# A change to a kernel

A Trainium2 kernel in Tile. Each change is traced through the code before it is run; then its result is given, and at the end why.

## The inputs

From the reference program:

~~~python
kernel_name = 'mk_decoder_postln_d1_seqx_r8_1fca56'
~~~

The reference program's inputs, by name, type and shape:

~~~text
x: float32 [32, 64, 512]
ctx_4096: float32 [32, 64, 512]
L0_attn_freqs_cos: float32 [1, 64]
L0_attn_freqs_sin: float32 [1, 64]
L0_attn_wq: float32 [4096, 512]
L0_attn_wk: float32 [1024, 512]
L0_attn_wv: float32 [1024, 512]
L0_attn_wo: float32 [512, 4096]
L0_attn_k_cache: float32 [128, 32, 8, 128]
L0_attn_v_cache: float32 [128, 32, 8, 128]
L0_attn_block_idx: int32 [16]
L0_xattn_Wq: float32 [512, 4096]
L0_xattn_bq: float32 [4096]
L0_xattn_Wkv: float32 [512, 2048]
L0_xattn_bkv: float32 [2048]
L0_xattn_Wo: float32 [4096, 512]
L0_xattn_bo: float32 [512]
L0_ffn_W: float32 [512, 512]
L0_ffn_b: float32 [512]
L0_ffn_A: float32 [8, 512, 16]
L0_ffn_B: float32 [8, 16, 512]
L0_ffn_p_scores: float32 [8]
~~~

## The kernel

This version passes the check below. Parts that the changes do not touch are left out, as marked.

~~~python
import math
from contextlib import ExitStack
import concourse.bass as bass
import concourse.tile as tile
from concourse import mybir
from concourse.masks import make_identity
from concourse._compat import with_exitstack
F32 = mybir.dt.float32
I32 = mybir.dt.int32
AF = mybir.ActivationFunctionType
ALU = mybir.AluOpType
AX = mybir.AxisListType
# ... lines 13 to 15 left out
NH, NKV, HD = 32, 8, 128
REP = NH // NKV
NT = 2048
SEQ = 64
TB = 512
NTB = NT // TB
TPB = TB // P
# ... lines 23 to 31 left out
MOVES = (
# ... lines 33 to 74 left out
):
# ... lines 76 to 85 left out
    bk = const.tile([P, NKV], F32, name="bk")
    bv = const.tile([P, NKV], F32, name="bv")
    acc = [act.tile([P, TPB, DIM], F32, tag=f"acc{b}", name=f"acc{b}") for b in range(NTB)]
# ... lines 89 to 118 left out
    def transpose_block(tb, name, tags):
        for j in range(TPB):
# ... lines 121 to 134 left out
    def layernorm_parts(tb, name, by_act=False):
        a = acc[tb]
        rstd = small.tile([P, TPB], F32, tag="rstd", name=f"rstd_{name}_{tb}")
        mv = small.tile([P, TPB, 2], F32, tag="mv", name=f"mv_{name}_{tb}")
# ... lines 139 to 145 left out
        def stats():
            for j in range(TPB):
                tile_stats(j)
            deviation()
        def scale():
            nc.vector.reciprocal(rstd, rstd)
            for j in range(TPB):
# ... lines 153 to 156 left out
        shift = small.tile([P, TPB], F32, tag="shift", name=f"shift_{name}_{tb}")
# ... lines 158 to 165 left out
        if by_act:
            return (
                [*(lambda j=j: tile_stats(j) for j in range(TPB)), deviation],
                [head, *(lambda j=j: piece(j) for j in range(TPB))],
# ... lines 170 to 289 left out
    class Queries(Product):
        def __init__(self, left, right, qT, name, tags, bias=None):
# ... lines 292 to 295 left out
            self.early = False
# ... lines 297 to 305 left out
        def step(self, i):
# ... lines 307 to 322 left out
            elif i == 7:
                y = self.mul("y", 7)
                k = c[1, 1] if self.early else c[1, 0]
# ... lines 326 to 329 left out
            elif i == 5 and self.early:
# ... lines 331 to 340 left out
    RIGHT = {1: 0, 5: 1, 2: 2, 3: 3, 7: 4, 6: 5, 4: 6}
# ... lines 342 to 382 left out
    class DeepQueries:
# ... lines 384 to 391 left out
        def step(self, s, i):
# ... lines 393 to 399 left out
            for j in range(len(js)):
                nc.tensor.matmul(
                    o[:, j, :], self.left[s][:, j, LEFT[i], :], self.right[s][:, j, RIGHT[i], :],
# ... lines 403 to 524 left out
    kv_all = [[dram.tile([P, 2, 2, HF], F32, name=f"kv{g}_{tb}") for tb in range(NTB)]
              for g in range(NKV)]
    KV_ORDER = (1, 6, 5, 7, 2, 4, 3)
    def kv_left_parts(gp, pre):
# ... lines 529 to 531 left out
        for dst, (k, m) in ((w[1], (0, 0)), (w[2], (1, 0)), (w[4], (1, 1)), (s21, (0, 1))):
            for i in range(2):
                c0 = (i * NKV + 2 * gp + m) * HD
# ... lines 535 to 558 left out
    with ExitStack() as ph:
# ... lines 560 to 592 left out
        nc.vector.tensor_scalar(off, off, float(NKV), None, ALU.mult)
# ... lines 594 to 596 left out
        nc.vector.tensor_scalar(row_f, blk_f, float(BLOCK * NKV), off, ALU.mult, ALU.add)
# ... lines 598 to 600 left out
        def load_group(g, queue=nc.scalar):
            ws = []
            for tag, src in (("wk", wkT), ("wv", wvT)):
# ... lines 604 to 609 left out
                else:
                    spread.append(load)
# ... lines 612 to 665 left out
                )
            nc.scalar.activation(
                kTs[g].rearrange("p (s b k) -> p s b k", s=2, k=SQ)[:, :, SHARED, :],
                pk.rearrange("p (s k) -> p s k", s=2), AF.Copy, scale=nrm2,
            )
            nc.scalar.copy(vs[g][:, NKT, :], pv)
        def cached_keys(g, tag="po1"):
            kr = kr_cur.pop(g)
            pt = bank([P, NKT, P], f"pkt{g}", tag)
            for t in range(NKT):
                nc.tensor.transpose(pt[:, t, :], kr[:, t, :], ident)
            dst = kTs[g].rearrange("p (s b k) -> p s b k", s=2, k=SQ)
            for r0, b0 in ((0, 0), (2, SHARED + 1)):
                nc.scalar.activation(
                    dst[:, :, b0 : b0 + NKT, :],
                    pt[:, :, r0 * SQ : (r0 + 2) * SQ].rearrange("p t (s k) -> p s t k", s=2),
                    AF.Copy, scale=SCALE,
                )
        units = [(g, tb, h) for g in range(NKV) for tb in range(NTB) for h in range(REP)]
        qTs, Ts, pTs, oTs, pos, ps_ = {}, {}, {}, {}, {}, {}
        def query_block(n, i):
            q, h = qTs[n // REP], units[n][2]
            if n < PLAIN * REP:
                return q[:, h, i * P : (i + 1) * P]
            return deep_view(q)[:, HOMES[h % 2, i % 2], 2 * (h // 2) + i // 2, :]
        def scores(n, i):
            scores_first(n, i)
            scores_last(n, i)
        def scores_first(n, i, between=None):
            g, tb, h = units[n]
            u = f"{g}_{tb}_{h}_{i}"
            s = sc.tile([P, 2, 512], F32, tag="sc", name=f"s{u}")
            for a in range(2):
                nc.tensor.matmul(
                    s[:, a, :HALF], query_block(n, i),
                    kTs[g][:, a * HALF : (a + 1) * HALF], start=True, stop=True,
                )
            if i and (n, i - 1) in unscaled:
                scale(n, i - 1)
            nmax = small.tile([P, 1], F32, tag="nmax", name=f"nmax{u}")
            nc.vector.tensor_reduce(nmax, s[:, :, :HALF], AX.XY, ALU.max, negate=True)
            run_some(late, len(late))
            if between:
                between()
            p = sb.tile([P, NKEY], F32, tag="p", name=f"p{u}", bufs=3)
            den = small.tile([P, 1], F32, tag="den", name=f"den{u}")
            nc.scalar.activation(
                p.rearrange("q (a k) -> q a k", a=2), s[:, :, :HALF], AF.Exp,
                bias=nmax, accum_out=den,
            )
            if i == 0:
                Ts[n] = sb.tile([P, NBK, TPB, SQ], F32, tag="T", name=f"T{g}_{tb}_{h}")
                flush()
            else:
                turn(n, i - 1)
            ps_[n, i] = p, den
        def scores_last(n, i):
            if delayed(n) and i < TPB - 1:
                unscaled.add((n, i))
            else:
                scale(n, i)
        unscaled = set()
# ... lines 728 to 739 stand in the diff
            ps_[n, i] = p
            if i == TPB - 1:
                turn(n, i)
        def turn(n, i):
            nc.vector.transpose(
                Ts[n][:, :, i, :], ps_.pop((n, i)).rearrange("q (b k) -> q b k", k=SQ)
            )
        def move(n, ranges=range(NQD), queue=nc.sync):
            if n // 2 not in pTs:
                pTs[n // 2] = sb.tile([P, NQD, NPC, P], F32, tag="pT", name=f"pT{n // 2}")
            for r in ranges:
                b0, nb, c0 = MOVES[n % 2][r]
                for a in range(NQD):
                    queue.dma_start(
                        out=pTs[n // 2][r * SQ : (r + 1) * SQ, a, c0 : c0 + nb, :],
                        in_=Ts[n][a * SQ : (a + 1) * SQ, b0 : b0 + nb, :, :].rearrange(
                            "p b t k -> p b (t k)"
                        ),
                    )
        def weighted(n, rows, v, chunk, **marks):
            nc.tensor.matmul(
                pos[n].rearrange("d (a q) -> d a q", a=NQD), vs[units[n][0]][rows, v, :],
                pTs[n // 2][rows, :, chunk, :], skip_group_check=True, **marks,
            )
        def values(n, c0, c1):
            g, tb, h = units[n]
            if c0 == 0:
                pos[n] = bank([P, TB], f"po{g}_{tb}_{h}", f"po{n % 2}")
            for c in range(c0, c1):
                chunk = c if n % 2 == 0 else SHARED + 1 + c
                weighted(n, slice(0, P), c, chunk, start=(c == 0), stop=False)
        def shared_values(n):
            for i in range(2):
                rows = slice(i * SEQ, (i + 1) * SEQ)
                weighted(n - 1 + i, rows, NKT, SHARED, start=False, stop=True)
            b = n // REP
            g, tb, h = units[n]
            o = big.tile([P, 2, TB], F32, tag=f"oT{h // 2}", name=f"oT{g}_{tb}_{h // 2}")
            oTs.setdefault(b, []).append(o)
            for i in range(2):
                nc.scalar.copy(
                    o[:, i, :].rearrange("d (t a k) -> d a t k", t=TPB, a=NQD),
                    pos.pop(n - 1 + i).rearrange("d (a t k) -> d a t k", a=NQD, t=TPB),
                )
            del pTs[n // 2]
            if h == REP - 1:
                left = output_sums(oTs.pop(b), f"so{g}_{tb}")
                pjs[b] = Projection(left, wo_cur[g], tb, f"w{g}_{tb}", {k: "w" for k in "xyz"})
        wq_cur, wo_cur, tok, qrs, pjs, reads = {}, {}, {}, {}, {}, []
        wo_next = {}
        ORDER = (1, 2, 6, 7, 4, 5, 3)
        W_ORDER = (1, 2, 5, 3, 6, 7, 4)
        N = len(units)
        NB = N // REP
        PER = NTB * REP
        def columns(g):
            return slice(g * REP * HD, (g + 1) * REP * HD)
        def start_queries(b, tags):
            g, tb, _ = units[b * REP]
            qTs[b] = big.tile([P, REP, TB], F32, tag="qT", name=f"qT{g}_{tb}", bufs=2)
            qrs[b] = Queries(wq_cur[g], tok.pop(b), qTs[b], f"q{g}_{tb}", tags)
        def q_step(n):
            b = n // REP + 1
            if b < NB:
                if b not in qrs:
                    start_queries(b, {"x": "q", "y": "w" if b == 1 else "q", "z": "q"})
                    qrs[b].todo = list((1, 2, 6, 5, 7, 3, 4) if b == 1 else ORDER)
                    qrs[b].early = b == 1
                i = qrs[b].todo.pop(0)
                qrs[b].step(i)
                reads.append(qrs[b].read)
                if i in (5, 7) and not qrs[b].early and not {5, 7} & set(qrs[b].todo):
                    reads.append(qrs[b].corner)
        def w_step(b):
            if not 0 <= b < NB:
                return
            pj = pjs[b]
            if not hasattr(pj, "todo"):
                pj.todo = list(W_ORDER)
            i = pj.todo.pop(0)
            pj.step(i)
            reads.append(pj.read)
# ... lines 822 to 830 stand in the diff
            if not pj.todo:
                del pjs[b]
        def flush():
            while reads:
                reads.pop(0)()
        PLAIN = 2 * NTB + 1
        late, spread = [], []
        HOMES = {(1, 0): 0, (0, 0): 1, (0, 1): 2, (1, 1): 3}
        SELF_ORDER = (1, 6, 7, 4, 5, 3, 2)
        flat = "p a b c -> p (a b c)"
        wdeep = (
            wqs.rearrange(flat).rearrange("p (j i n) -> p j i n", j=4, i=7),
            rooms.rearrange(flat)[:, : 21 * P].rearrange("p (j i n) -> p j i n", j=3, i=7),
        )
        spares = [
            rooms.rearrange(flat)[:, (21 + 4 * i) * P : (25 + 4 * i) * P].rearrange("p (i n) -> p i n", i=4) for i in range(2)
        ]
        tq = tqp.tile([P, 7, 4, P], F32, name="tq")
        tq_all = [dram.tile([P, 7, 7, P], F32, name=f"tq{tb}") for tb in range(NTB)]
        dself = txs.rearrange(flat).rearrange("p (j k n) -> p j k n", j=4, k=4)
        def deep_view(q):
            return q.rearrange("p h t -> p (h t)").rearrange("p (v k n) -> p v k n", v=4, k=4)
        def run_some(todo, count):
            for _ in range(min(count, len(todo))):
                todo.pop(0)()
        def outer_sums(todo, p, left):
            add = ALU.add
            def tt(*args):
                todo.append(lambda: nc.gpsimd.tensor_tensor(*args))
            if left:
                tt(p[4], p[0], p[1], sub)
                tt(p[1], p[1], p[3], add)
                tt(p[5], p[1], p[0], sub)
            else:
                tt(p[4], p[3], p[1], sub)
                tt(p[1], p[1], p[0], sub)
                tt(p[5], p[3], p[1], sub)
            tt(p[6], p[2], p[5], sub)
        def token_leaves(tb):
            pv = tq.rearrange("p r j n -> p (r j n)").rearrange("p (i j n) -> p i j n", i=4, j=7)
            p = [pv[:, i, :, :] for i in range(4)]
            r11, y1, y2, y3, r12, r21, r22 = (pv[:, :, j, :] for j in range(7))
            quarters = xD[tb].rearrange("b p (i n) -> p i b n", i=4)
            def load(i):
                def run():
                    nc.gpsimd.dma_start(out=pv[:, i, 0, :], in_=quarters[:, i, 0, :])
                    nc.gpsimd.dma_start(out=pv[:, i, 4:7, :], in_=quarters[:, i, 1:4, :])
                return run
            def tt(*args):
                return lambda: nc.gpsimd.tensor_tensor(*args)
            def store_operand(slot, i):
                def store():
                    nc.gpsimd.dma_start(out=tq_all[tb][:, slot, :, :], in_=p[i])
                return store
            return [
                (0, load(0)), (1, load(1)), (2, load(3)), (3, load(2)),
                (5, tt(y2, r22, r12, sub)), (6, tt(y1, r12, r11, sub)),
                (7, tt(y3, r22, y1, sub)), (8, tt(r12, r21, y3, sub)),
                (9, store_operand(0, 0)), (10, store_operand(2, 2)), (11, store_operand(3, 3)),
                (12, tt(p[1], p[1], p[0], sub)), (13, store_operand(1, 1)),
                (14, tt(p[3], p[3], p[1], sub)), (15, store_operand(5, 3)),
                (16, tt(p[0], p[3], p[0], sub)), (17, store_operand(4, 0)),
                (18, tt(p[2], p[2], p[3], sub)), (19, store_operand(6, 2)),
# ... lines 894 to 919 left out
        def load_tokens(b, s, *slots):
            if PLAIN <= b < NB:
                for r in slots:
                    nc.gpsimd.dma_start(
                        out=tq[:, r, : 4 - s, :],
                        in_=tq_all[b % NTB][:, r, 4 * s : 4 + 3 * s, :],
                    )
        class SelfQueries:
# ... lines 928 to 933 left out
            def step(self, s, i):
# ... lines 935 to 939 left out
                for j in range(js):
                    nc.tensor.matmul(
                        o[:, j, :], wdeep[s][:, j, LEFT[i], :], tq[:, RIGHT[i], j, :],
# ... lines 943 to 973 left out
        sub = ALU.subtract
        t = {i: txs[:, i - 1, :, :] for i in range(1, 5)}
        for j in range(NKT):
            gather_keys(0, j)
        for i in range(2):
            nc.gpsimd.tensor_copy(
                x128[:, :, i * SEQ : (i + 1) * SEQ].rearrange("p c (j k) -> p c j k", j=TPB),
                xTs[0].rearrange("p c (j k) -> p c j k", j=TPB)[:, :, :, : SEQ // TPB],
            )
        nc.vector.tensor_tensor(t[1], q[0, 1], q[0, 0], sub)
        nc.vector.tensor_tensor(wq0[7], wq0[1], wq0[5], sub)
        nc.vector.tensor_tensor(wq0[5], wq0[5], wq0[4], ALU.add)
        nc.vector.tensor_tensor(t[2], q[1, 1], t[1], sub)
        nc.vector.tensor_tensor(wq0[6], wq0[5], wq0[1], sub)
        rotate(0, 0, NKT // 2)
        nc.vector.tensor_tensor(wq0[3], wq0[2], wq0[6], sub)
        rotate(0, NKT // 2, NKT)
        nc.vector.tensor_tensor(nrm2, cs2, cs2, ALU.mult)
        nc.vector.tensor_tensor(sn2, sn2, sn2, ALU.mult)
        nc.vector.tensor_tensor(nrm2, nrm2, sn2, ALU.add)
        nc.vector.tensor_scalar(nrm2, nrm2, SCALE, None, ALU.mult)
        wq_cur[0] = wq0
        tok[0] = {1: q[0, 0], 2: q[1, 0], 3: q[1, 1], 4: t[4], 5: t[1], 6: t[2], 7: t[3]}
        start_queries(0, {"x": "q", "y": "w", "z": "po0"})
        first = qrs[0]
        c = first.c
        first.step(1)
        first.step(2)
        z = first.mul("z", 5, True)
        y = first.mul("y", 6, True)
        new_keys(0)
        nc.vector.tensor_tensor(c[1, 1], z, c[1, 0], ALU.add)
        nc.vector.tensor_tensor(c[0, 1], y, c[1, 0], ALU.add)
        nc.vector.tensor_tensor(t[3], q[1, 1], q[0, 1], sub)
        for j in range(NKT):
            gather_values(0, j)
        cached_keys(0, "s0")
        first.mul("z", 3)
        nc.vector.tensor_tensor(t[4], q[1, 0], t[2], sub)
        nc.vector.tensor_tensor(c[0, 1], z, c[0, 1], ALU.add)
        tok[1] = token_operands(xTs[1])
        wo_sums = []
        wo_cur[0] = load_right(
            woT[columns(0), :], "wo0", nc.gpsimd, first=wo_cur[0], held=wo_sums
        )
        def last_products(i):
            if i == 7:
                first.mul("y", 7)
                reads.append(lambda: nc.vector.tensor_tensor(c[1, 1], y, c[1, 1], ALU.add))
            else:
                first.mul("y", 4)
                reads.append(lambda: nc.vector.tensor_tensor(c[1, 0], y, c[1, 0], ALU.add))
        begin.close()
        ph.enter_context(tc.manual_schedule(engines={
            mybir.EngineType.PE, mybir.EngineType.DVE, mybir.EngineType.Activation,
            mybir.EngineType.Pool,
        }))
        short = {0, 1, 2, *range(N - REP, N - 1)}
        prep, dqs, rotations = [], {}, []
        leaves, full = {}, set()
        for tb in range(NTB):
            for place, part in token_leaves(tb):
                place += (16, 46, 66, 86)[tb]
# ... lines 1037 to 1043 stand in the diff
            if r == REP and g + 1 < NKV:
                load_group(g + 1, nc.gpsimd)
            if r in gathers and g + 1 < NKV:
                gather_keys(g + 1, gathers[r])
            if 0 < n <= PER:
                b2, j = divmod(n - 1, TPB)
                args = dict(out=acc[b2][:, j, :], in_=rows(x, b2)[:, j, :])
                if n < REP:
                    nc.scalar.dma_start(**args)
                else:
# ... lines 1054 to 1063 stand in the diff
                if k == 0:
                    xTs[b2] = token_room(b2, f"xT{b2}")
                for c in (2 * k, 2 * k + 1):
                    load = lambda b2=b2, c=c, queue=nc.gpsimd if b else nc.sync: load_pieces(
                        xTs[b2], xT_in, b2 % NTB, c, queue=queue
                    )
                    if b:
                        spread.append(load)
                    else:
                        load()
            if n >= N - REP:
                if n == N - REP:
                    encT[0] = big.tile([P, NC, TB], F32, tag="qT", name="encT0", bufs=2)
                    kvw[0], kv_loads, kv_sums = kv_left_parts(0, "wq")
                load_pieces(encT[0], encT_in, 0, h)
                for load in kv_loads[3 * h : 3 * h + 3]:
                    load()
            steps = {0: "qwqw", 1: "qw q", 2: "wqwq", 3: "w qw"}[h]
            if n == (PLAIN - 2) * REP - 1:
                steps = "w wq"
            def step(place):
                if n < REP:
                    i = {(0, 0): 7, (0, 2): 4}.get((n, place))
                    if i:
                        last_products(i)
                        if i == 4:
                            token_sums(xTs[1], "tx1", nc.gpsimd)
                    elif (n, place) in ((0, 1), (0, 3), (1, 0), (1, 1), (1, 2), (2, 0), (2, 2)):
                        q_step(n)
                elif steps[place] == "q":
                    q_step(n)
                elif steps[place] == "w":
                    w_step(b - 2 if h < 2 else b - 1)
                flush()
            def spare_bank():
                if n % 2 == 0 and later:
                    later.pop(0)()
            def query(idx):
                nb = b + 1
                if nb < PLAIN:
# ... lines 1104 to 1113 stand in the diff
                    run_some(prep, 1)
                elif nb < NB:
                    last = nb % NTB == NTB - 1 and nb + 1 < NB
                    if idx == 0:
                        dqs[nb] = SelfQueries(nb)
                    if 1 <= idx < 15:
                        s, i = divmod(idx - 1, 7)
                        load_tokens(nb + s, 1 - s, RIGHT[SELF_ORDER[i]])
                    if idx < 14:
                        s, i = divmod(idx, 7)
                        dqs[nb].step(s, SELF_ORDER[i])
                        flush()
                        if i == 6:
                            dqs[nb].post(s)
                            if last:
                                spread.extend((load_first, load_second)[s](units[n][0] + 1))
                    if idx in (7, 14, 15):
                        run_some(spread, 1)
                    if last and idx in (11, 15):
                        assert not spread
                        prep.extend((first_sums if idx == 11 else second_sums)())
                    if last and idx > 11:
                        run_some(prep, 1)
                if idx == 5:
                    run_some(wo_sums, 1)
                run_some(prep, 1)
            def project():
                c = b - 2 if h < 2 else b - 1
                w_step(c)
                pj = reads.pop().__self__
                pj.reads.pop(0)()
                if pj.reads:
                    late.append(pj.read)
                run_some(spread, 1)
                run_some(prep, 1)
            first_half = 2 if n % 2 == 0 else 3
            if n == 2:
                wo_sums.pop()()
            if n < (PLAIN - 2) * REP or n >= N - REP:
                def leaf(place):
                    for part in leaves.pop(4 * (n - 1) + place, ()):
                        part()
                    if 4 * (n - 1) + place not in full:
                        run_some(spread, 1)
                scores(n, 0)
                step(0)
                leaf(0)
                spare_bank()
                run_some(rotations, 1)
                scores(n, 1)
                if n - 1 in short:
                    move(n - 1, (3,), nc.gpsimd)
                if n == N - 1:
                    kv_sums()
                if n >= 2:
                    values(n - 2, 0, first_half)
                leaf(1)
                step(1)
                scores(n, 2)
                step(2)
                if h == 1 and b:
                    run_some(wo_sums, 1)
                leaf(2)
                run_some(rotations, 1)
                if r in gathers and g + 1 < NKV:
                    gather_values(g + 1, gathers[r])
                scores(n, 3)
                if n >= 2:
                    values(n - 2, first_half, NKT)
                    if n % 2:
                        shared_values(n - 2)
                leaf(3)
                step(3)
                spare_bank()
            else:
                assert not leaves
                k = REP * h
                filled = h == 1 and b + 1 >= PLAIN and b + 1 < NB
                scores(n, 0)
                project()
                run_some(rotations, 1)
                scores_first(n, 1, lambda: query(k))
                scores_last(n, 1)
                if n - 1 in short:
                    move(n - 1, (3,), nc.gpsimd)
                values(n - 2, 0, first_half)
                query(k + 1)
                run_some(rotations, 1)
                scores(n, 2)
                if h != 1:
                    project()
                elif filled:
                    query(6)
                spare_bank()
                if r in gathers and g + 1 < NKV:
                    gather_values(g + 1, gathers[r])
                scores_first(n, 3, None if filled else lambda: query(k + 2))
                scores_last(n, 3)
                values(n - 2, first_half, NKT)
                if n % 2:
                    shared_values(n - 2)
                query(k + 3)
                spare_bank()
            if h == REP - 1:
                if b + 2 < PLAIN:
                    run_some(spread, len(spread))
                    g2, tb2, _ = units[(b + 2) * REP]
                    tok[b + 2] = token_sums(xTs.pop(b + 2), f"tx{g2}_{tb2}", nc.gpsimd)
                    if tb2 == 0:
                        wq_cur[g2] = load_left(wqT[:, columns(g2)], f"wq{g2}", nc.gpsimd)
                elif b + 2 > NB:
                    encR[0] = token_sums(encT[0], "te0", nc.gpsimd)
            move(n, (0, 1, 2) if n in short else range(NQD))
        encT[1] = big.tile([P, NC, TB], F32, tag="qT", name="encT1", bufs=2)
        load_pieces(encT[1], encT_in, 1, *range(NC))
        room = sb.tile([P, NBK, TPB, SQ], F32, tag="T", name="kvroom")
        room = room.rearrange("p b t k -> p (b t k)")
        tiles = [
            room[:, i * 2 * TB : (i + 1) * 2 * TB].rearrange("p (j s n) -> p j s n", j=2, s=2)
            for i in range(2)
        ]
        kv0 = keys_values(0, 0, tiles, {"x": "q", "y": "y2", "z": "z2"})
        def kv_step(*steps):
            for i in steps:
                kv0.step(i)
                flush()
# ... lines 1240 to 1243 left out
        values(N - 2, 0, NKT)
# ... lines 1245 to 1250 left out
        values(N - 1, 0, NKT)
        shared_values(N - 1)
# ... lines 1253 to 1266 left out
    with ExitStack() as ph:
# ... lines 1268 to 1310 left out
        units = [(g, tb) for g in range(NKV) for tb in range(NTB)]
# ... lines 1312 to 1330 left out
        with ExitStack() as st:
# ... lines 1332 to 1342 left out
                encR[tb] = token_sums(encT[tb], f"te{tb}", nc.gpsimd, ke, f"te{tb}_")
            pairs = [(gp, tb) for gp in range(NKV // 2) for tb in range(NTB)][1:]
            NST = 7 * len(pairs)
            room = d_in.rearrange(flat)[:, : NC * TB].rearrange(
                "p (b k j) -> p b k j", b=DIM // SQ, k=SQ
            )
            fill, also = {}, {}
            def place(step, todo):
                while step in fill:
                    step += 1
                fill[step] = todo
                return step + 1
            def at(step, *todo):
                while step % 7 in (0, 4):
                    step += 1
                also.setdefault(step, []).extend(todo)
                return step
            def halves(step, parts):
                first, second = parts
                step = at(step, lambda: run(first), lambda: run(second, 2))
                return at(step + 4, lambda: run(second))
            for k, tb in enumerate((1, 2, 3, 0)):
                stats, (head, *pieces) = layernorm_parts(tb, "a", by_act=True)
                i = place(17 * k, lambda stats=stats: run(stats, 2))
                i = place(i, lambda stats=stats: run(stats))
                i = place(i + 1, head)
                for j in (0, 2):
                    while i % 7 not in (2, 5):
                        i += 1
                    at(i, *pieces[j : j + 2])
                    for jj in (j, j + 1):
                        last = place(
                            i + 1 + jj - j, lambda tb=tb, j=jj: turn_rows(acc[tb][:, j, :], room, j)
                        ) - 1
                    i += 1
                at(last, lambda: move_rows(room, raw0))
                ready = halves(last + 9, token_parts(tb, raw0))
                turned_at = turned_at + [last] if k else [last]
            also.setdefault(ready, []).append(lambda: load_xq(0, raw0))
            halves(ready + 4, weight_parts(raw0))
            i = 0
            for tb, last in zip((1, 2, 3, 0), turned_at):
                i = max(i, last + 2)
                for j in range(TPB):
                    while i in fill or i - 1 in fill and i + 1 in fill:
                        i += 1
                    i = place(i, lambda tb=tb, j=j: add_bias(tb, j)) + 1
            def queries(n):
                q = deep_queries(
                    n, [{"x": "u", "z": "v", "w": "w"}, {"x": "w", "z": "v", "w": "u"}]
                )
                for s in range(2):
                    for group in ((1, 5), (6, 2), (7,), (3, 4)):
                        for i in group:
                            q.step(s, i)
                            q.read()
                        if i == 2:
                            next_operands(n + 1, s, slice(0, 3))
                        if i == 4:
                            shifts.extend(q.post(s))
                            next_operands(n + 1, s, slice(3, 7))
                        yield
# ... lines 1405 to 1411 stand in the diff
            for k, (gp, tb) in enumerate(pairs):
                if k == len(pairs) - 1:
                    tiles = [o.rearrange("p s (j n) -> p s j n", j=2)
                             for o in output_tiles("lastkv")]
                    nc.scalar.activation(warm, d_in[:, 0, 0, :1], AF.Exp, scale=0.0)
                else:
                    tiles = [ke.tile([P, 2, 2, HF], F32, tag=f"c{i}", name=f"c{gp}_{tb}_{i}",
                                     bufs=2) for i in range(2)]
                pr = keys_values(gp, tb, tiles, {"x": f"x{k % 2}", "y": f"y{k % 2}", "z": "z"})
                for i in KV_ORDER:
                    pr.step(i)
                    pr.read()
                    if step in turns_of:
                        next(turns_of[step])
                    if step in fill:
                        fill.pop(step)()
                    run(also.pop(step, []))
                    step += 1
                store_kv(gp, tb, tiles)
                if (gp, tb) == (0, 1):
                    context_sums(3)
                    left_ready()
                if tb == NTB - 1 and gp < 2:
                    kvw[gp + 2], loads, sums = kv_left_parts(gp + 2, ("wq", "wo")[gp])
                    run(loads)
                    at(step + (10, 13)[gp], sums)
                if gp == 3 and tb == 2:
                    load_xq(1)
                    for n in range(2):
                        load_kv(n)
            assert not fill and not also
            psum.pop()
        sb = ph.enter_context(tc.tile_pool(name="xa", bufs=2))
        exps = [sb.tile([P, 2 * REP, SEQ], F32, name=f"exps{i}", bufs=1) for i in range(2)]
        d_2 = sb.tile([P, 7, 4, P], F32, name="d_2", bufs=1)
        psum.append(ph.enter_context(tc.tile_pool(name="xps", bufs=1, space=PSUM)))
        sc = ph.enter_context(tc.tile_pool(name="xsc", bufs=2, space=PSUM))
        NPR = TPB // 2
        XYZ = {k: f"w{k}" for k in "xyz"}
        QS = [{"x": "qx", "z": "qz", "w": "qy"}, {"x": "qy", "z": "qz", "w": "qx"}]
        def scores(n):
            for pr in range(2):
                g, tb = units[n]
                s = sc.tile([P, 2 * REP, SEQ], F32, tag="sc", name=f"sx{g}_{tb}_{pr}")
                for i in range(2):
                    for h in range(REP):
                        for b in range(2):
                            c0 = i * P + b * SEQ
                            nc.tensor.matmul(
                                s[b * SEQ : (b + 1) * SEQ, i * REP + h, :],
                                qTs[n][:, h, pr * HF + c0 : pr * HF + c0 + SEQ],
                                kvs[n][:, pr, 0, c0 : c0 + SEQ], start=True, stop=True,
                            )
                ss[n, pr] = s
        def largest(n, pr):
            mxs[pr] = small.tile([P, 2 * REP], F32, tag="mx", name=f"mx{n}_{pr}")
            nc.vector.tensor_reduce(mxs[pr], ss[n, pr], AX.X, ALU.max)
        def exponentials(n, pr):
            g, tb = units[n]
            s = ss.pop((n, pr))
            shape = [P, 2 * REP, SEQ]
            es[pr] = e = exps[pr]
# ... lines 1474 to 1488 left out
        def turn(n, pr):
            g, tb = units[n]
            if pr == 0:
                Ts[n] = sb.tile([P, 2, TPB * REP, SQ], F32, tag="T", name=f"Tx{g}_{tb}", bufs=1)
# ... lines 1493 to 1496 left out
        def move(n):
            g, tb = units[n]
            T = Ts.pop(n)
            pT = sb.tile([P, 2, TPB * REP * SQ], F32, tag="pT", name=f"pTx{g}_{tb}", bufs=1)
# ... lines 1501 to 1509 left out
        def attend(n, tags=("qy", "wz", "wx", "wy"), ahead=()):
# ... lines 1511 to 1519 left out
            o5 = [o.rearrange("d h (q t b k) -> d t b h k q", t=TPB, b=2, q=TPB) for o in oTs[n]]
# ... lines 1521 to 1539 left out
            for pr in range(2):
                for j in range(2):
                    for b in range(2):
                        for i in range(2):
                            dst = o5[j][:, 2 * pr + i, b, :, :, :]
                            src = po[pr, b][:, i, j * HF // 2 : (j + 1) * HF // 2].rearrange(
                                "d (h k q) -> d h k q", h=2, q=TPB
# ... lines 1547 to 1551 left out
            if 0 < n < N - 1:
# ... lines 1553 to 1557 left out
        def projected(n):
            g, tb = units[n]
            del pjs[n]
            if g == NKV - 1:
# ... lines 1562 to 1564 left out
        def turn_parts(tb):
            room = sb.tile([P, DIM // SQ, SQ, TPB], F32, tag="room", name=f"room2_{tb}", bufs=1)
            parts = [lambda j=j: turn_rows(acc[tb][:, j, :], room, j) for j in range(TPB)]
# ... lines 1568 to 1585 left out
        def feed_forward(tb, ptag, ztags, mtags, between={}):
# ... lines 1587 to 1598 left out
            for i in range(TPB):
                run(list(between.get(i, ())))
                u = f"{tb}_{i}"
                cols = slice(i, None, TPB) if tb == 1 else slice(i * P, (i + 1) * P)
# ... lines 1603 to 1605 left out
                late = (0, TPB - 1) if tb < 2 else (0,)
# ... lines 1607 to 1629 left out
        N = len(units)
# ... lines 1631 to 1635 left out
        LAST = N - 1
        def w(n, *products):
            for i in products:
                pjs[n].step(i)
                pjs[n].read()
                if i == products[-1] and i == 4:
                    projected(n)
        for n in range(LAST - 1):
# ... lines 1644 to 1693 left out
            if m % NTB == NTB - 1 and m // NTB + 1 < NKV:
# ... lines 1695 to 1707 left out
                parts(n, (turn, 1))
                move(n)
                q_step(1, 7)
                w(0, 2, 6)
                q_step(1, 3, 4)
                q_sums(1)
                w(0, 5, 7, 3, 4)
            elif n == LAST - 2:
                pjs[n - 1].step(1)
                pjs[n - 1].reads.pop(0)()
                q_step(0, 3)
                pjs[n - 1].read()
                q_step(0, 4)
                q_sums(0)
                q_step(1, 1, 5)
                parts(n, (weights, 1))
                w(n - 1, 2)
                parts(n, (turn, 0))
                w(n - 1, 6)
                parts(n, (turn, 1))
                move(n)
                run(shifts)
                w(n - 1, 5, 7, 3, 4)
                q_step(1, 6, 2, 7)
                stats, (head, *pieces) = norms[0]
                attend(n, ("wz", "wx", "wy", "qx"), [stats.pop(0), stats.pop(0)])
                q_step(1, 3, 4)
                q_sums(1)
            else:
                pjs[n - 1].step(1)
                pjs[n - 1].reads.pop(0)()
                q_step(0, 3)
                pjs[n - 1].read()
                q_step(0, 4)
                q_sums(0)
                q_step(1, 1, 5)
                parts(n, (weights, 1), (turn, 0))
                w(n - 1, 2)
                parts(n, (turn, 1))
                move(n)
                q_step(1, 6, 2, 7)
                w(n - 1, 6)
                q_step(1, 3, 4)
                q_sums(1)
                w(n - 1, 5, 7, 3, 4)
            if units[n][1] == 0:
                load_xo(units[n][0])
            if m % NTB == 0 and 1 < m // NTB + 1 < NKV:
                load_xq(m // NTB + 1)
        def transposes(tb, *tags):
            return [transpose_tile(tb, j, tag) for j, tag in enumerate(tags)]
        n = LAST - 1
        load_ffn()
        scores(n)
        run(stats)
        head()
        run(pieces)
        w(n - 1, 1)
        parts(n, (largest, 0), (largest, 1))
        w(n - 1, 5)
        parts(n, (exponentials, 0), (exponentials, 1))
        w(n - 1, 6)
# ... lines 1770 to 1781 stand in the diff
        move(n)
        units_order.close()
        ph.enter_context(tc.manual_schedule(
            engines={mybir.EngineType.PE, mybir.EngineType.Pool}
        ))
        def norm(tb, turned):
            stats, scale = norms[tb]
            run(stats)
            run(scale)
            if turned:
                turns, moves = turn_parts(tb)
                run(turns)
                moves()
        def softmax(n):
            for part in (largest, exponentials, denominators, weights, turn):
                parts(n, (part, 0), (part, 1))
            move(n)
        norm(1, True)
        feed_forward(0, "sc", ("wz", "qz", "qx", "qz"), ("sc", "sc", "sc", "qy"),
                     {3: [lambda: attend(LAST - 1, ("qy", "wz", "wx", "wy"))]})
        scores(LAST)
        pjs[LAST - 1].tags = {"x": "wx", "y": "qy", "z": "wz"}
        feed_forward(1, "wx", ("qx", "qz", "qx", "qz"), ("wy", "sc", "sc", "sc"), {
            0: [lambda: softmax(LAST)],
            1: [lambda: w(LAST - 1, 1)],
            2: [lambda: w(LAST - 1, 5)],
            3: [lambda: w(LAST - 1, 6, 3)],
        })
        w(LAST - 1, 7)
        attend(LAST, ("wy", "wz", "qx", "qz"))
        w(LAST - 1, 2, 4)
        norm(2, False)
        turned = transposes(2, "qx", "qz", "qy", "qx")
        w(LAST, 1, 5, 6, 3, 7)
        run(turned, 2)
        w(LAST, 2)
        run(turned)
        w(LAST, 4)
        norm(3, False)
        feed_forward(2, "sc", ("wx", "wz", "wx", "wz"), ("sc",) * TPB,
                     {3: transposes(3, "qx", "qz", "wy", "qy")})
        feed_forward(3, "sc", ("qx", "qz", "wx", "wz"), ("sc",) * TPB)
def kernel(**inputs):
    import numpy as np
    import concourse.bacc as bacc
    from concourse.bass_utils import run_bass_kernel_spmd
    g = {k: np.asarray(a) for k, a in inputs.items()}
    def in_blocks(a):
        a = a.reshape(2, 2, P, 2, 2, P)
        return a.transpose(1, 4, 2, 0, 3, 5).reshape(4, P, 4 * P)
    feature_major = g["x"].reshape(NTB, P, TPB, DIM).transpose(3, 0, 2, 1).reshape(DIM, NT)
    laid = {
        "x": g["x"].reshape(NT, DIM),
        "xT": feature_major,
        "xD": np.stack([in_blocks(a) for a in np.split(feature_major, NTB, axis=1)]),
        "wqD": np.stack([in_blocks(a) for a in np.split(g["L0_attn_wq"].T, NKV, axis=1)]),
        "encT": g["ctx_4096"].reshape(NT, DIM).T,
        "cos": g["L0_attn_freqs_cos"].reshape(HD // 2),
        "sin": g["L0_attn_freqs_sin"].reshape(HD // 2),
        "cos2": np.repeat(g["L0_attn_freqs_cos"].reshape(HD // 2, 1), 2, axis=0),
        "sin2": np.repeat(g["L0_attn_freqs_sin"].reshape(HD // 2, 1), 2, axis=0),
        "wqT": g["L0_attn_wq"].T,
# ... lines 1844 to 1846 left out
        "k_cache": g["L0_attn_k_cache"].reshape(NBLK * BLOCK, NKV * HD),
        "v_cache": g["L0_attn_v_cache"].reshape(NBLK * BLOCK, NKV * HD),
# ... lines 1849 to 1852 left out
        "xbk": g["L0_xattn_bkv"][: NKV * HD].reshape(NKV, HD).T,
        "xbv": g["L0_xattn_bkv"][NKV * HD :].reshape(NKV, HD).T,
# ... lines 1855 to 1876 left out
~~~

## The check

Each version is built for the chip and then run in the instruction-level simulator with its race detector on. The run must end, and the outputs must be finite and agree with the reference within bounds. A version can fail by a data race, a semaphore race, a deadlock, NaN or inf, wrong values, a read of memory that it has not written, or a refusal by the build. The simulator fills memory that was never written with NaN and refuses most reads of bytes that still belong to an earlier tile. Tile gives a tile its slot at its first write; tiles of one tag take their slots in the order in which the code first writes them, while other ready work may be reordered; a deadlock over slots is found when the kernel is built.

## Change 1, to the kernel above

~~~diff
--- before.py
+++ after.py
@@ -728,12 +728,12 @@
         def busy(n):
             return n >= (PLAIN - 2) * REP and 2 * REP + 2 <= n % PER < 3 * REP + 2
         def delayed(n):
-            return REP <= n < N - REP
+            return REP <= n
         def scale(n, i):
             unscaled.discard((n, i))
             p, den = ps_[n, i]
             nc.vector.reciprocal(den, den)
-            if n < REP or i % 2 and (n < 12 or n >= N - REP) or delayed(n) and i < TPB - 1 or busy(n):
+            if n < REP or i < TPB - 1 or busy(n):
                 nc.scalar.activation(p, p, AF.Copy, scale=den)
             else:
                 nc.vector.tensor_scalar(p, p, den, None, ALU.mult)
@@ -822,9 +822,9 @@
             g, tb, _ = units[b * REP]
             if tb == NTB - 1 and g + 1 < NKV:
                 src, name = woT[columns(g + 1), :], f"wo{g + 1}"
-                if i == 2:
+                if i == 5:
                     wo_next[g + 1] = load_right_first(src, name, nc.gpsimd, spread)
-                if i == 3:
+                if i == 6:
                     load_right_second(src, name, wo_next[g + 1], nc.gpsimd, spread)
                 if not pj.todo:
                     wo_cur[g + 1] = right_operands(name, wo_next.pop(g + 1), nc.gpsimd, wo_sums)
@@ -1037,7 +1037,7 @@
                 leaves.setdefault(place, []).append(part)
                 if part.__name__ == "store":
                     full.add(place)
-        gathers = {4: 0, 5: 1, 6: 2, 8: 3}
+        gathers = {4: 0, 5: 1, 6: 2, 7: 3}
         for n in range(N):
             b, h = divmod(n, REP)
             g, r = units[n][0], n % PER
@@ -1054,10 +1054,10 @@
                     spread.append(lambda args=args: nc.gpsimd.dma_start(**args))
             if r == 2 * REP and g + 1 < NKV:
                 later.append(lambda g=g: new_keys(g + 1))
-            if r == 2 * REP + 1 and g + 1 < NKV:
                 rotations = [
                     lambda g=g, t=t: rotate(g + 1, t, t + NKT // 2) for t in (0, NKT // 2)
                 ]
+            if r == 2 * REP + 1 and g + 1 < NKV:
                 later.append(lambda g=g: cached_keys(g + 1))
             b2, k = b + 2, h - (b == 0)
             if b2 < PLAIN and k in (0, 1):
@@ -1104,10 +1104,10 @@
                     if idx in (1, 2, 3, 4, 5, 8, 9):
                         q_step(n)
                         flush()
-                    if 8 <= idx < 15:
-                        load_tokens(nb + 1, 0, RIGHT[SELF_ORDER[idx - 8]])
+                    if 1 <= idx < 8:
+                        load_tokens(nb + 1, 0, RIGHT[SELF_ORDER[idx - 1]])
                     loads = load_first(PLAIN // NTB) + load_second(PLAIN // NTB)
-                    for k in {6: (1,), 7: (2,), 9: (0,), 10: (3, 4)}.get(idx, ()):
+                    for k in {7: (1,), 8: (2,), 9: (0,), 11: (3,), 12: (4,)}.get(idx, ()):
                         loads[k]()
                     if idx == 11:
                         prep.extend(first_sums() + second_sums())
@@ -1405,7 +1405,7 @@
             warm = small.tile([P, 1], F32, tag="warm", name="warm", bufs=1)
             context_sums(2)
             early = [queries(n) for n in range(2)]
-            turns_of = {NST - 19 + i: early[0] for i in range(8)}
+            turns_of = {NST - 18 + i: early[0] for i in range(8)}
             turns_of.update({NST - 8 + i: early[1] for i in range(8)})
             at(NST - 10, lambda: run(shifts))
             step = 0
@@ -1770,12 +1770,11 @@
         turned = transposes(0, "qx", "qz", "qy", "qx")
         run(turned, 2)
         parts(n, (denominators, 0), (denominators, 1))
-        w(n - 1, 3)
+        w(n - 1, 2, 7)
         run(turned)
-        w(n - 1, 7)
         run(shifts)
         parts(n, (weights, 0))
-        w(n - 1, 2)
+        w(n - 1, 3)
         parts(n, (weights, 1), (turn, 0))
         w(n - 1, 4)
         parts(n, (turn, 1))
~~~

### Trace

1. The hunks in order.
   - `delayed` loses its upper bound and `scale` picks ScalarE for every `i < TPB - 1`. This touches `p`, `den` and `unscaled`.
   - The two next-`wo` loads move from products 2 and 3 to products 5 and 6. This touches `spread`, `wo_next` and `wo_sums`.
   - `gathers` maps 7 instead of 8 to 3.
   - `rotations` are set at r = 8 instead of 9.
   - `load_tokens` runs at idx 1..7 instead of 8..14, and the deep `wq` loads shift idx. This touches `tq`, `wqs`, `rooms` and `prep`.
   - `early[0]` starts one step later.
   - Products 3, 7, 2, 4 become 2, 7, 3, 4 in the tail.

2. `delayed`. For n = N-4..N-1, `scores_last(n, 0)` now adds (n, 0) to `unscaled`. Does every such p get scaled before its turn? `scores_first(n, 1)` runs `if i and (n, i - 1) in unscaled: scale(n, i - 1)`, and its later `turn(n, i - 1)` pops `ps_`, which `scale` has replaced by `p`. The same holds for i = 2 and i = 3. At i = 3 `i < TPB - 1` is false, so `scale` and `turn` run at once. For 4 <= n < N-4 the old condition already gave ScalarE for i < 3. Tag `p` has `bufs=3`, and at most two are live. An ACTIVATE with a [P,1] scale from SBUF is legal. This hunk closes on `scores_first`.

3. `gathers` and `rotations`. At r = 4, 5, 6, 7 pieces 0..3 of the next group are gathered. At r = 8 the two rotations are queued, and both `run_some(rotations, 1)` calls of that n run them, after the r = 7 gather in program order. `cached_keys` is appended at r = 9 and popped by `spare_bank` only at even n, so at r = 10, after both rotations. `new_keys` still runs at r = 8. No order is lost.

4. Token loads. With n >= 28 and nb < PLAIN = 9, only b = 7 (nb = 8) takes this branch. `load_tokens(9, 0, ...)` reads `tq_all[1]` and writes `tq[:, r, :4, :]`. Are the leaves, which also use `tq`, done? `assert not leaves` holds on this path, and the last leaf place is at most 86 + 19 = 105, inside n = 27. The slots 0..6 are all covered by `SELF_ORDER`. Tile orders the DRAM write and read.

5. Deep `wq` loads. Load 4 now comes at idx 12, while `prep.extend(first_sums() + second_sums())` comes at idx 11. Items run before load 4: two at idx 11 (the branch's `run_some` and the final one), then one in `project` at h = 3. `first_sums` stands first in the list, and the steady path runs `first_sums` before `second_sums`, so load 4 (the last of the second set) would matter only if `first_sums` had fewer than three items. Its body is left out. The printed lines show no fault here.

6. `wo` loads, early path. Block c = 3 (g = 0, tb = 3) takes its W steps at h = 2 places 0, 2 and h = 3 places 0, 3 of b = 4, then h = 0 places 1, 3 and h = 1 place 1 of b = 5. In `W_ORDER` these are 1, 2, 5, 3, 6, 7, 4. Formerly both loads were queued by the end of b = 4, where `run_some(spread, len(spread))` emptied `spread`. Now product 6 falls at n = 20, after that flush. At the top of n = 20 r = 4, so `load_group(2, nc.gpsimd)` appends its loads through `spread.append(load)`, which is inside a loop over wk and wv, so two if one per tag; two `load_pieces` follow. `leaf` slots before the held sum at n = 21 (after `step(2)`): four in n = 20, then `leaf(0)` and `leaf(1)`, six in all. Less four, two remain for the second set.

7. `wo` loads, steady path, c = 7. Product 5 runs at b = 8, h = 3, in the first `project`. Slots there: two `project` calls and idx 14, 15, so four for the first set. At b = 9, h = 0, n = 36: r = 4, so `load_group(g + 1, nc.gpsimd)` appends its loads (at least two by step 6's reading) first. Then `project` runs product 6, which passes `spread` to `load_right_second`, and takes one item; the second `project` takes another. Queries 0..3 take none, since only idx 7, 14, 15 run `spread`. So both slots go to wk and wv.

8. Continuing at n = 37, h = 1. `project` runs `w_step(7)` with product 4. `pj.todo` is empty, so `right_operands(name, wo_next.pop(...), nc.gpsimd, wo_sums)` is called with no load of the second set issued. Only afterwards does `project` run `run_some(spread, 1)`, which issues one. `query(4)` issues none. `query(5)` reaches `if idx == 5: run_some(wo_sums, 1)`, the held sums. The next slot is idx 7, after them.

9. Does the second set hold more than one load, or do the sums made at once read it? The bodies of `load_right_second` and `right_operands` are left out. The old positions gave the set time: queued at product 3 in h = 3, ahead of wk and wv, with that `project`, idx 14, 15 and two `project` calls of h = 0, five slots less what remained of the first set. The new order leaves zero slots before `right_operands` and one before the held sums. A right operand of four quadrants split as two and two would leave at least one quadrant unread from DRAM when the Pool sums take it. In program order the read then precedes the write, so no dependency makes it wait, and the bytes are unwritten or an older tile's. Only one load of the second set, with every sum held, would fit.

10. `assert not spread`. It is met at b % 4 == 2, idx 11 and 15. From b % 4 == 1, h = 1 on there are ample slots, so the late queue drains before it.

11. `early[0]`. Its eight turns cover NST-18..NST-11. `at(NST - 10, ...)` moves to NST-9 because (NST-10) % 7 is 4, so `shifts` are filled by then, and `early[1]` starts at NST-8.

12. Tail products. After 1, 5, 6 come 2, 7, 3, 4. Each `step` is followed by its `read`, and 4 stays last for `projected`. In most other blocks 2 precedes 7 and 3, as in 1, 2, 6, 5, 7, 3, 4. Whether the `Projection` read of 2 depends on 3 is left out, but that order shows it need not.

13. Weighing. The scaling, gathers, rotations, tokens and step shifts close on printed lines. The `wo` loads do not: the second set now queues behind wk and wv, and its consumer comes with too few `spread` slots. The forecast is that the Pool sums would read an operand not yet loaded, first met in the steady path at c = 7, reported as a read of unwritten or stale bytes. The doubt lies in the number of loads in the unseen helper.

Verdict before the run: it reads memory that it has not written, or goes out of bounds (chance of passing: 37 in 100).

### Result

The version read memory that it had not written, or went out of bounds.

~~~text
RuntimeError: Attempt to read data for sbuf tensor wo1_3_2297 (id: 375) accessed memory that's potentially conflicting with
  - wo0_3_292 (line 222, id: 43)
~~~

## Trying a fix

The message says a read of `wo1_3` touches bytes still held by `wo0_3`: the operand was not yet written. That is block 3, not the c = 7 of steps 7 to 9. Step 6 counted six slots and missed `full`. `token_leaves(2)` starts at 66, so its stores fill places 76, 77, 79 and 81. `leaf` before product 4 covers 76 to 81, hence `spread` advances only at 78 and 80, for the loads queued first by `load_group`. Product 6 queued the second set behind them and behind `load_pieces`; `right_operands` then ran at n = 21. The line `if i == 6:` set it off, by missing the flush ending b = 4. The repair must issue every queued load before `right_operands`. Draining there serves both paths and keeps the later positions.

~~~diff
--- before.py
+++ after.py
@@ -828,4 +828,5 @@
                     load_right_second(src, name, wo_next[g + 1], nc.gpsimd, spread)
                 if not pj.todo:
+                    run_some(spread, len(spread))
                     wo_cur[g + 1] = right_operands(name, wo_next.pop(g + 1), nc.gpsimd, wo_sums)
             if not pj.todo:
~~~

After product 4 the drain puts both sets of loads in the program before any sum of `right_operands`, held or not, at c = 3 and at every later group's last block. Tile then orders read after write. It also issues the waiting token loads a little earlier; their old tiles appear to have had their last printed uses by then. A slot conflict in a left-out helper, or a second fault elsewhere in the change, remains possible. Chance of passing: 77 in 100.

The patched version passed the check.

The run confirms that draining `spread` before `right_operands` removes the read of an unwritten operand; the patched version was not run on a chip. It cures the fault and keeps products 5 and 6 as load points. The try said that the repair must issue every queued load before `right_operands`; only the `wo` loads had to stand before the sums that read them, and the drain issues the others along with them. It gives up the spacing of whatever is still queued at product 4, later `load_pieces` included. That `load_group` and the sums behave as the try took them rests on left-out lines. The passing run shows no further place to mend, though no hunk was tested alone.

## Why change 1 failed

The rule comes from the check: most reads of bytes that still belong to an earlier tile are refused, so a load has to stand in the program before its consumer. Before the change, product 3 queued the second set in n = 19, and `run_some(spread, len(spread))` at that block's end issued it. On a chip the read would take old weights, since no earlier load stands in program order to wait for: wrong values.

The trace in hindsight. The mechanism was right, the place wrong: steps 8 and 9 followed c = 7, but the fault is met first in block c = 3.

Step 6 is false: "six in all. Less four, two remain for the second set". Four of the six places are in `full`, so two slots drain and none remains. Step 13 is false: "first met in the steady path at c = 7".

Step 9 rested on the left-out bodies of `load_right_second` and `right_operands`. The result settles that an operand is read before its load at c = 3. The failing version stopped there, so c = 7 was not shown to fail; the patched version drains the queue on both paths and passes. Step 5 rested on the left-out `first_sums`; with load 4 still at idx 12, the patched version passes.

To carry over. When a queued load is moved later, count the queue slots left before its consumer, for each path separately, striking out slots that a condition such as `full` skips and checking which full drain the move now misses.
